# A change to a kernel

A Trainium2 kernel in Tile. Each change is traced through the code before it is run; then its result is given, and at the end why.

## The inputs

From the reference program:

~~~python
kernel_name = 'mk_prb_d1_jaxref_r8_fd708a'
_drawn_inputs = setup_inputs
def setup_inputs(seed: int=0):
    np.random.seed(seed)
    _w = jnp.asarray
    def _L0_attn_setup():
        import jax, jax.numpy as jnp
        import numpy as np
        N_HEADS = 16
        LOCAL_WINDOW = 64
        ROPE_BASE = 10000.0
        def _rotate_half(x):
            x1 = x[..., 0::2]
            x2 = x[..., 1::2]
            return jnp.stack((-x2, x1), axis=-1).reshape(x.shape)
        def _rope_cache(T, hd, dtype):
            half = hd // 2
            inv_freq = 1.0 / ROPE_BASE ** (jnp.arange(half, dtype=dtype) / half)
            t = jnp.arange(T, dtype=dtype)
            freqs = t[:, None] * inv_freq[None, :]
            cos = jnp.repeat(jnp.cos(freqs), 2, axis=-1)
            sin = jnp.repeat(jnp.sin(freqs), 2, axis=-1)
            return (cos, sin)
        key = jax.random.key(seed)
        k1, k2, k3, k4 = jax.random.split(key, 4)
        B, T, C = (2, 256, 128)
        x = jax.random.normal(k1, (B, T, C), dtype=jnp.float32)
        Wqkv = jax.random.normal(k2, (3 * C, C), dtype=jnp.float32) * 0.02
        Wproj = jax.random.normal(k3, (C, C), dtype=jnp.float32) * 0.02
        bproj = jax.random.normal(k4, (C,), dtype=jnp.float32) * 0.02
        return {'x': x, 'Wqkv': Wqkv, 'Wproj': Wproj, 'bproj': bproj}
    _L0_attn_in = _L0_attn_setup()
    def _L0_ffn_setup():
        import jax, jax.numpy as jnp
        import numpy as np
        NUM_EXPERTS = 8
        TOP_K = 2
        D = 128
        H = 4 * D
        B, S = (4, 256)
        key = jax.random.key(seed)
        ks = jax.random.split(key, 8)
        s = 0.02
        return {'x': jax.random.normal(ks[0], (B, S, D), dtype=jnp.float32), 'gate_w': jax.random.normal(ks[1], (NUM_EXPERTS, D), dtype=jnp.float32) * s, 'gate_b': jnp.zeros((NUM_EXPERTS,), dtype=jnp.float32), 'w1': jax.random.normal(ks[2], (NUM_EXPERTS, D, H), dtype=jnp.float32) * s, 'b1': jnp.zeros((NUM_EXPERTS, H), dtype=jnp.float32), 'w2': jax.random.normal(ks[3], (NUM_EXPERTS, H, D), dtype=jnp.float32) * s, 'b2': jnp.zeros((NUM_EXPERTS, D), dtype=jnp.float32)}
    _L0_ffn_in = _L0_ffn_setup()
    _d = {'L0_attn_x': _L0_attn_in['x'], 'L0_attn_Wqkv': _L0_attn_in['Wqkv'], 'L0_attn_Wproj': _L0_attn_in['Wproj'], 'L0_attn_bproj': _L0_attn_in['bproj'], 'L0_ffn_gate_w': _L0_ffn_in['gate_w'], 'L0_ffn_gate_b': _L0_ffn_in['gate_b'], 'L0_ffn_w1': _L0_ffn_in['w1'], 'L0_ffn_b1': _L0_ffn_in['b1'], 'L0_ffn_w2': _L0_ffn_in['w2'], 'L0_ffn_b2': _L0_ffn_in['b2']}
    _x0 = _d['L0_attn_x']
    _d['L0_attn_x'] = jax.random.normal(jax.random.fold_in(jax.random.key(seed), 1), (32, 256, 128), dtype=_x0.dtype)
    del _x0
    return _d
def setup_inputs(seed=0):
    import zlib
    import numpy as np
    out = dict(_drawn_inputs(seed))
    spreads = {'L0_ffn_gate_b': (0.0, 0.1), 'L0_ffn_b1': (0.0, 0.48), 'L0_ffn_b2': (0.0, 0.1)}
    factors = {'L0_attn_Wqkv': 6.39, 'L0_attn_Wproj': 6.27, 'L0_attn_bproj': 2.773}
    for name, (base, spread) in spreads.items():
        noise = np.random.default_rng([zlib.crc32(name.encode()), seed]).standard_normal(out[name].shape)
        drawn = base * np.exp(spread * noise) if base else spread * noise
        out[name] = jnp.asarray(drawn.astype(out[name].dtype))
    for name, factor in factors.items():
        out[name] = (out[name] * factor).astype(out[name].dtype)
    return out
~~~

## The kernel

This version passes the check below. Parts that the changes do not touch are left out, as marked.

~~~python
import math
from contextlib import ExitStack
import numpy as np
import concourse.bass as bass
import concourse.tile as tile
from concourse import mybir
from concourse.masks import make_identity
from concourse._compat import with_exitstack
F32 = mybir.dt.float32
I32 = mybir.dt.int32
BF16 = mybir.dt.bfloat16
AF = mybir.ActivationFunctionType
ALU = mybir.AluOpType
AX = mybir.AxisListType
PSUM = bass.MemoryType.PSUM
P = 128
NH = 16
HD = 8
WIN = 64
T = 256
NE = 8
EPS = 1e-5
ROPE_BASE = 10000.0
NEG = -1.0e30
TB = 512
NT = TB // P
BT = 256
NF, NHB, NHU = 57, 21, 14
NB = NF + NHB
HT = BT // 2
ER = 8192 + HT
NI = NHB - NHU
NG = 4
HB = 64
NR = HB + 12
C_COS = 0
C_SIN = 256
C_HEAD = 512
C_MQ = 516
C_MK = 772
C_PICK = 964
C_PRE = 1220
C_TIE = 1348
C_NUM = 1356
C_BASE = 1364
C_RUN = C_BASE + NE
C_BLK = C_RUN + 17 * NE
C_AT = C_BLK + NB
C_ROW = C_AT + NB
C_VOID = C_ROW + 128
C_ALL = C_VOID + 15
ROW = 130
def constants():
    f = np.float32
    c = np.zeros((P, C_ALL), f)
    p = np.arange(P)
    e = np.arange(NE)
    c[:, C_PRE : C_PRE + P] = p[:, None] < p[None, :]
    c[:, C_TIE : C_TIE + NE] = NE - e
    c[:, C_HEAD : C_HEAD + 4] = (p % 4)[:, None] == np.arange(4)[None, :]
    c[:, C_NUM : C_NUM + NE] = e
    n = np.arange(NB)
    c[:, C_BLK : C_BLK + NB] = np.where(n < NF, n, n - NF)
    c[:, C_AT : C_AT + NB] = np.where(n < NF, BT * n, HT * (n - NF - NHU) + NE * ER)
    c[:, C_ROW : C_ROW + 128] = p[:, None] + P * np.arange(128)[None, :]
    c[:, C_BASE : C_BASE + NE] = ER * e
    c[:, C_RUN : C_RUN + 17 * NE] = np.arange(17 * NE) % 17 > 0
    c[:, C_VOID : C_VOID + 15] = 2 * 8192 + HT * np.arange(15)[None, :] + p[:, None]
    r = (p % HB)[:, None]
    k = np.arange(2 * HB)[None, :]
    ok = (k >= r) & (k <= r + WIN)
    c[:, C_MQ : C_MQ + 2 * HB] = np.where(ok & (k >= HB), f(0), f(NEG))
    c[:, C_MQ + 2 * HB : C_MQ + 4 * HB] = np.where(ok, f(0), f(NEG))
    q = np.arange(HB)[None, :]
    c[:, C_MK : C_MK + HB] = np.where(q >= r, f(0), f(NEG))
    c[:, C_MK + HB : C_MK + 2 * HB] = np.where(q <= r, f(0), f(NEG))
    c[:, C_MK + 2 * HB : C_MK + 3 * HB] = NEG
    for i in range(4):
        at = C_PICK + HB * i
        c[:HB, at : at + HB] = np.eye(HB, dtype=f)
        c[HB + 3 * i : HB + 3 * i + 3, at : at + HB] = 1
    half = HD // 2
    inv = f(1.0) / f(ROPE_BASE) ** (np.arange(half, dtype=f) / f(half))
    freq = np.arange(T, dtype=f)[None, :] * inv[p % 32 // 8][:, None]
    c[:, C_COS : C_COS + T] = np.cos(freq)
    c[:, C_SIN : C_SIN + T] = np.sin(freq) * np.where(p % 8 < 4, f(-1), f(1))[:, None]
    return c, np.zeros((P, 2 * P), f)
@with_exitstack
def tile_layer(
# ... lines 90 to 100 left out
    b2: bass.AP,
    cst: bass.AP,
    zero: bass.AP,
    out: bass.AP,
):
    nc = tc.nc
    B, _, D = x.shape
    H = w1.shape[2]
    NHC = H // P
    NU = B * T // TB
    NN = NU * NT
    GN = NN // NG
    WROW = H + NHC * D + D
    xf = x.rearrange("b t d -> (b t) d")
    of = out.rearrange("b t d -> (b t) d")
    keep = ctx.enter_context(tc.tile_pool(name="keep", bufs=1))
    def kept(name, shape, dtype=F32):
        return keep.tile(shape, dtype, tag=name, name=name)
    EN = mybir.EngineType
# ... lines 120 to 123 left out
    def pool(name, bufs, **kw):
        return pools.enter_context(tc.tile_pool(name=name, bufs=bufs, **kw))
    fixed, work = pool("fixed", 1), pool("work", 2)
# ... lines 127 to 129 left out
    xnp = early.enter_context(tc.tile_pool(name="xnp", bufs=1))
    small = early.enter_context(tc.tile_pool(name="small", bufs=2))
    xns = [xnp.tile([P, NT, ROW], F32, tag=f"xn{u}", name=f"xn{u}") for u in range(NU)]
    raw = ExitStack()
    rawp = raw.enter_context(tc.tile_pool(name="raw", bufs=1))
    ident = kept("ident", [P, P])
    make_identity(nc, ident)
    c = kept("c", [P, C_ALL])
    wqkv_n = rawp.tile([P, 3, D], F32, tag="wqkv_n", name="wqkv_n")
    gw_n = rawp.tile([NE, D], F32, tag="gw_n", name="gw_n")
    wproj_n = rawp.tile([P, D], F32, tag="wproj_n", name="wproj_n")
    gb = kept("gb", [P, NE])
    b1_n = kept("b1_n", [NE, H])
    b2_n = rawp.tile([NE, D], F32, tag="b2_n", name="b2_n")
    bp_n = rawp.tile([NE, D], F32, tag="bp_n", name="bp_n")
# ... lines 145 to 147 left out
    nc.scalar.dma_start(out=b2_n, in_=b2)
    xs = [kept(f"x{u}", [P, NT, D]) for u in range(NU)]
    def load_x(u, tiles=slice(0, NT)):
        at = u * TB
        nc.sync.dma_start(
            out=xs[u][:, tiles, :],
            in_=xf[at + tiles.start * P : at + tiles.stop * P, :].rearrange(
                "(n p) d -> p n d", p=P
            ),
        )
    load_x(0, slice(0, 2))
    nc.sync.dma_start(out=wqkv_n, in_=wqkv.rearrange("(t p) c -> p t c", p=P))
    nc.sync.dma_start(out=c[:, 0:C_MQ], in_=cst[:, 0:C_MQ])
    load_x(0, slice(2, 4))
    nc.sync.dma_start(out=c[:, C_MQ:C_PICK], in_=cst[:, C_MQ:C_PICK])
    load_x(1)
    nc.sync.dma_start(out=c[:, C_PICK:C_ALL], in_=cst[:, C_PICK:C_ALL])
    nc.sync.dma_start(out=wproj_n, in_=wproj)
    def loads_late():
        for u in range(2, NU):
            yield False
            load_x(u)
            if u == 2:
                nc.sync.dma_start(out=b1_n, in_=b1)
    xs_d = tc.dram_tile([NE * ER + NI * HT, ROW], F32, name="xs_d")
    ys_d = tc.dram_tile([2 * B * T + (NE + NI) * HT, D], F32, name="ys_d")
    w_d = tc.dram_tile([NE, P, WROW], F32, name="w_d")
    b2_d = tc.dram_tile([NE, D], F32, name="b2_d")
    cos = c[:, C_COS : C_COS + T].unsqueeze(1).to_broadcast([P, 2, T])
    sin = c[:, C_SIN : C_SIN + T].unsqueeze(1).to_broadcast([P, 2, T])
    wT = kept("wT", [P, 3, D])
    gwT = kept("gwT", [P, NE])
    wpT = kept("wpT", [P, D])
    nhalf = kept("nhalf", [P, NT])
    w_all = kept("w_all", [P, NN, NE])
    goes = kept("goes", [P, 2, NN, 2], I32)
    slot = kept("slot", [P, NN, 2], I32)
    run = kept("run", [P, NE, GN + 1])
    ends = kept("ends", [1, NE], I32)
    exps = kept("exps", [1, 2, NB], I32)
    b1_b = kept("b1_b", [P, NHC, NB])
    ones = kept("ones", [P, P])
    xnT = [kept(f"xnT{u}", [P, TB]) for u in range(NU)]
    def weights(misc):
        pw = misc("pw")
        for t in range(3):
            nc.tensor.transpose(pw[:, t * D : (t + 1) * D], wqkv_n[:, t, :], ident)
        for t in (1, 0):
            natural = pw[:, t * D : (t + 1) * D].rearrange(
                "p (i s d) -> p i d s", i=4, s=4
            )
            nc.vector.tensor_copy(
                wT[:, t, :].rearrange("p (i d s) -> p i d s", i=4, d=HD), natural
            )
        nc.vector.tensor_copy(wT[:, 2, :], pw[:, 2 * D : 3 * D])
    def weights_gates(misc):
        pw2 = misc("pw2")
        nc.tensor.matmul(pw2[:, 0:NE], lhsT=gw_n, rhs=ident[0:NE, 0:NE], start=True, stop=True)
        nc.vector.tensor_copy(gwT, pw2[:, 0:NE])
    def weights_late(misc):
        pw3 = misc("pw3")
        nc.tensor.transpose(pw3[:, 0:D], wproj_n, ident)
        nc.vector.tensor_copy(wpT, pw3[:, 0:D])
        nc.vector.tensor_add(b2_n, b2_n, bp_n)
        nc.sync.dma_start(out=b2_d[:, :], in_=b2_n)
    mq = kept("mq", [P, 2, 2 * HB], BF16)
    unit = kept("unit", [P, P], BF16)
    unit2 = kept("unit2", [P, HB], BF16)
    pick_i = kept("pick_i", [NR, 4, HB], BF16)
    own, nxt, non = (slice(C_MK + HB * n, C_MK + HB * (n + 1)) for n in range(3))
    def masks():
        nc.vector.tensor_copy(
            mq, c[:, C_MQ : C_MQ + 4 * HB].rearrange("p (n k) -> p n k", n=2)
        )
        nc.vector.tensor_copy(unit2[0:HB, :], ident[0:HB, 0:HB])
        nc.vector.tensor_copy(unit2[HB:P, :], ident[HB:P, HB:P])
    def masks_late():
        nc.vector.tensor_copy(unit, ident)
        nc.vector.tensor_copy(
            pick_i, c[0:NR, C_PICK : C_PICK + 4 * HB].rearrange("p (i k) -> p i k", i=4)
        )
    def norm(u, lo=0, hi=NT):
        tiles, nt, name = slice(lo, hi), hi - lo, f"{u}_{lo}"
        st = small.tile([P, NT, 6], F32, tag="st", name=f"st{name}")
        mv = small.tile([P, NT, 2], F32, tag="mv", name=f"mv{name}")
        for n in range(nt):
            if n % 2 == 0:
                yield True
            nc.vector.bn_stats(st[:, n, :], xs[u][:, lo + n, :])
            nc.vector.bn_aggr(mv[:, n, :], st[:, n, :])
        ve = small.tile([P, NT], F32, tag="ve", name=f"ve{name}")
        nc.vector.tensor_scalar_add(ve[:, 0:nt], mv[:, 0:nt, 1], EPS)
        rstd = small.tile([P, NT], F32, tag="rstd", name=f"rstd{name}")
        att.then(
            lambda: nc.gpsimd.tensor_tensor(rstd[:, 0:nt], ve[:, 0:nt], nhalf[:, 0:nt], ALU.pow)
        )
        yield False
        off = small.tile([P, NT], F32, tag="off", name=f"off{name}")
        nc.vector.scalar_tensor_tensor(
            off[:, 0:nt], mv[:, 0:nt, 0], -1.0, rstd[:, 0:nt], ALU.mult, ALU.mult
        )
        xn = xns[u]
        for n in range(nt):
            nc.scalar.activation(
                xn[:, lo + n, 0:D], xs[u][:, lo + n, :], AF.Identity,
                bias=off[:, n : n + 1], scale=rstd[:, n : n + 1],
            )
        yield False
        pt = misc(f"pt{name}")
        for n in range(nt):
            nc.tensor.transpose(pt[:, n * P : (n + 1) * P], xn[:, lo + n, 0:D], ident)
        nc.scalar.copy(xnT[u][:, lo * P : hi * P], pt[:, 0 : nt * P])
        yield False
        pg = misc(f"pg{name}")
        for n in range(nt):
            nc.tensor.matmul(
                pg[:, n * NE : (n + 1) * NE], lhsT=xnT[u][:, (lo + n) * P : (lo + n + 1) * P],
                rhs=gwT, start=True, stop=True,
            )
        nc.vector.tensor_add(
            w_all[:, u * NT + lo : u * NT + hi, :],
            pg[:, 0 : nt * NE].rearrange("p (n e) -> p n e", e=NE),
            gb.unsqueeze(1).to_broadcast([P, nt, NE]),
        )
    def route(g, rt, misc):
        tiles = slice(g * GN, (g + 1) * GN)
        def temp(name, shape, dtype=F32):
            return rt.tile(shape, dtype, tag=name, name=f"{name}_{g}")
        def wide(a):
            return a.unsqueeze(2).to_broadcast([P, GN, NE])
# ... lines 278 to 297 left out
        both = temp("both", [P, GN, NE])
# ... lines 299 to 308 left out
        row = temp("row", [P, GN, NE])
# ... lines 310 to 334 left out
    def blocks(rt, misc):
        yield False
        def temp(name, shape, dtype=F32):
            return rt.tile(shape, dtype, tag=name, name=name)
        after, base = run[:, :, GN], c[:, C_BASE : C_BASE + NE]
        def steps_of(name, more, size):
            n_i = temp(f"{name}_i", [P, NE], I32)
            nc.vector.scalar_tensor_tensor(n_i, after, float(more), base, ALU.add, ALU.subtract)
            nc.vector.tensor_single_scalar(
                n_i, n_i, size.bit_length() - 1, ALU.arith_shift_right
            )
            n = temp(name, [P, NE])
            nc.vector.tensor_copy(n, n_i)
            return n
# ... lines 349 to 351 left out
        def bounds(n, count):
            nc.vector.tensor_tensor_scan(
                f[:, n + 1, :], ones[:, 0:NE], count, 0.0, ALU.mult, ALU.add
            )
            nc.vector.tensor_sub(f[:, n, :], f[:, n + 1, :], count)
# ... lines 357 to 414 left out
    def numbers(u, k):
        nc.gpsimd.tensor_copy(
            xns[u][:, :, D:].bitcast(I32), goes[:, k, u * NT : (u + 1) * NT, :]
        )
    def spread_tile(n, k):
        spread.append(
            nc.gpsimd.indirect_dma_start(
                out=xs_d,
                out_offset=bass.IndirectOffsetOnAxis(ap=slot[:, n, k : k + 1], axis=0),
                in_=xns[n // NT][:, n % NT, :],
                in_offset=None,
            )
        )
    def apart(transfers, name):
        transfers = [t.ins for t in transfers]
        for t in transfers:
            tc.add_to_no_dep_group(name, t)
        for t in transfers:
            tc.declare_no_dep(t, group=name, reason="rows of their own")
    class Attention:
        def __init__(self, us, pools):
            self.us = us
            self.work, self.ps_m, self.ps_y, self.ps_s, fixed = pools
            self.fixed = fixed
            self.vsts, self.kms, self.qms, self.rss = [], [], [], []
            self.qk, self.half = {}, {}
            self.seqs = {}
            self.ended = set()
            self.added = set()
            self.warmed = []
            self.later = []
            self.past = []
        def then(self, work):
            self.later.append(work)
        def flush(self):
            for work in self.later:
                work()
            self.later.clear()
        def clear(self, n):
            fixed = self.fixed
            def put(a, value):
                if n == 0:
                    nc.gpsimd.memset(a, value)
                else:
                    some = ident[:, 0:1].to_broadcast(a.shape)
                    nc.scalar.activation(a, some, AF.Identity, bias=value, scale=0.0)
            vst = fixed.tile([P, 3, 4, 2, 32], F32, tag=f"vst{n}", name=f"vst{n}")
            put(vst.rearrange("p n i o k -> p (n i o k)"), 1.0)
            self.vsts.append(vst)
            if n > 0:
                km = fixed.tile([P, 4, HB + T], F32, tag=f"km{n}", name=f"km{n}")
                put(km.rearrange("p s t -> p (s t)"), 0.0)
                self.kms.append(km)
            qm = fixed.tile([P, 4, T], F32, tag=f"qm{n}", name=f"qm{n}")
            put(qm.rearrange("p s t -> p (s t)"), 0.0)
            self.qms.append(qm)
        def masks(self, n):
            yield False
            fixed = self.fixed
            pair = []
            self.rss.append(pair)
            for o, kinds in enumerate(((own, nxt, own, nxt), (non, own, nxt, own))):
                rs = fixed.tile([NR, 4, T], BF16, tag=f"rs{n}{o}", name=f"rs{n}{o}")
                for j, kind in enumerate(kinds):
                    nc.scalar.copy(
                        rs[0:HB, :, j * HB : (j + 1) * HB],
                        c[0:HB, kind].unsqueeze(1).to_broadcast([HB, 4, HB]),
                    )
                pair.append(rs)
                yield False
        def misc(self, name, dtype=F32):
            return self.ps_m.tile(
                [P, 2048 // mybir.dt.size(dtype)], dtype, tag="misc", name=name
            )
        def project(self, u, t, halves=slice(0, 2), alone=False):
            name = f"{'qk'[t]}{u}_{halves.start}"
            a = self.misc(f"p{name}")
            to = slice(halves.start * T, halves.stop * T)
            nc.tensor.matmul(a[:, to], lhsT=wT[:, t, :], rhs=xnT[u][:, to], start=True, stop=True)
            if (u, t) not in self.half:
                self.half[u, t] = [
                    self.work.tile(
                        [P, 2, T], F32, tag=("qT", "kT")[t], name=f"r{name}", bufs=2 + t
                    ),
                    self.work.tile([P, 2, T], F32, tag="rot", name=f"rot{name}"),
                ]
            ra, rb = (x[:, halves, :] for x in self.half[u, t])
            nc.vector.stream_shuffle(
                rb.rearrange("p b t -> p (b t)"), a[:, to], [n ^ 4 for n in range(32)]
            )
            if alone:
                nc.vector.tensor_mul(rb, rb, sin[:, halves, :])
            else:
                self.then(lambda: nc.gpsimd.tensor_mul(rb, rb, sin[:, halves, :]))
            nc.vector.tensor_mul(
                ra, a[:, to].rearrange("p (b t) -> p b t", t=T), cos[:, halves, :]
            )
        def sum(self, u, t, halves=slice(0, 2)):
            ra, rb = self.half[u, t]
            nc.vector.tensor_add(ra[:, halves, :], ra[:, halves, :], rb[:, halves, :])
            self.qk[u, t] = ra
        def alone(self, z, t, queues=(nc.sync,)):
            a = self.qk[z // 2, t][:, z % 2, :]
            to = (self.qms, self.kms)[t][z % 3]
            at = HB * t
            for s in range(4):
                queues[s % len(queues)].dma_start(
                    out=to[s::4, s, at : at + T], in_=a[s::4, :]
                )
        def alone_first(self):
            a = self.qk[0, 1][:, 0, :]
            for s in range(4):
                nc.scalar.activation(
                    self.kms[0][:, s, HB:], a, AF.Identity,
                    scale=c[:, C_HEAD + s : C_HEAD + s + 1],
                )
        def warm(self, n, tag="sl"):
            ps = self.ps_s.tile([P, 2, 4, P], F32, tag=tag, name=f"warm{len(self.warmed)}")
            self.warmed.append(n)
            some = ident.bitcast(BF16)
            for k in range(n):
                nc.tensor.matmul(
                    ps[:, k % 2, :, :], lhsT=some[:, 0:P],
                    rhs=some[:, 0:P].unsqueeze(1).to_broadcast([P, 4, P]),
                    start=True, stop=True, skip_group_check=True,
                )
        def v(self, z):
            u, t0 = z // 2, z % 2 * T
            pv = self.misc(f"pv{z}")
            for n in range(2):
# ... lines 545 to 548 left out
                )
            for rows, tiles, frm in (
                (slice(0, P), slice(0, 2), slice(0, 2)),
                (slice(0, HB), slice(2, 3), slice(1, 2)),
                (slice(HB, P), slice(2, 3), slice(0, 1)),
            ):
                flat = self.vsts[z % 3][rows, tiles].rearrange("p n i o k -> p (n i o k)")
                step = flat.ap[-1][0]
                n = tiles.stop - tiles.start
                nc.scalar.copy(
                    bass.AP(
                        tensor=flat.tensor, offset=flat.offset,
                        ap=[flat.ap[0], [64 * step, 4 * n], [48 * step, 2], [step, 16]],
                    ),
                    pv[rows, frm.start * P : frm.stop * P].rearrange(
                        "p (i o k) -> p i o k", o=2, k=16
                    ),
                )
        def high(self, z, m, ip):
            q, km = self.qk[z // 2, 0][:, z % 2, :], self.kms[z % 3]
            ps = self.ps_s.tile([P, 2, 4, P], F32, tag="sh", name=f"sh{z}_{m}{ip}")
            def masks():
                for ii in range(2):
                    half = slice(HB * ii, HB * ii + HB)
                    for h in range(2):
                        which = 0 if m == 0 and h == 0 else 1
                        nc.tensor.matmul(
                            ps[HB * h : HB * h + HB, ii, :, :],
                            lhsT=unit2[half, :],
                            rhs=mq[half, which, :].unsqueeze(1).to_broadcast([HB, 4, 2 * HB]),
                            start=True, stop=False, skip_group_check=True,
                        )
            def scores():
                for h in range(2):
                    t = 2 * m + h
                    for ii in range(2):
                        r = slice(32 * (2 * ip + ii), 32 * (2 * ip + ii) + 32)
                        nc.tensor.matmul(
                            ps[HB * h : HB * h + HB, ii, :, :],
                            lhsT=q[r, t * HB : (t + 1) * HB],
                            rhs=km[r, :, t * HB : (t + 2) * HB],
                            start=False, stop=True, skip_group_check=True,
                        )
                        yield
            def drain():
                if (m, ip) == (0, 0):
                    self.seqs[z] = dict(
                        mx=self.work.tile([P, 2, 4, 4], F32, tag="mx", name=f"mx{z}")
                    )
                mx = self.seqs[z]["mx"][:, m, 2 * ip : 2 * ip + 2, :]
                nc.vector.tensor_reduce(mx, ps, AX.X, ALU.max, negate=True)
                self.past.append(mx[0:1, 0, 0:1])
            return masks, scores, drain
        def parts(self, z):
            mx = self.seqs[z]["mx"]
            pc = self.work.tile([P, 2, 4, 4, 3], BF16, tag="pc", name=f"pc{z}")
            at = [pc[:, :, :, :, n].rearrange("p m s i -> p m i s") for n in range(3)]
            rest = self.work.tile([P, 2, 4, 4], F32, tag="rest", name=f"rest{z}")
            nc.vector.tensor_copy(at[0], mx)
            nc.vector.tensor_sub(rest, mx, at[0])
            nc.vector.tensor_copy(at[1], rest)
            nc.vector.tensor_sub(at[2], rest, at[1])
            self.seqs[z]["pc"] = pc
            self.past.append(pc[0:1, 0, 0, 0, 2:3])
        def parts_rows(self, z, both=False):
            pc = self.seqs[z]["pc"]
            pm = self.misc(f"pm{z}", BF16)
            for s in range(4):
                for m in range(2):
                    nc.tensor.transpose(
                        pm[HB:NR, s * T + m * P : s * T + m * P + P],
                        pc[:, m, s, :, :].rearrange("p i n -> p (i n)"), unit,
                    )
            for n, rs in enumerate(self.rss[z % 2]):
                (nc.vector.tensor_copy if both and n else nc.scalar.copy)(
                    rs[HB:NR, :, :], pm[HB:NR, :].rearrange("p (s t) -> p s t", s=4)
                )
        def less(self, z, n, ip, tag="sl"):
            k, qm, rs = self.qk[z // 2, 1][:, z % 2, :], self.qms[z % 3], self.rss[z % 2]
            ps = self.ps_s.tile([P, 2, 4, P], F32, tag=tag, name=f"sl{z}_{n}{ip}")
            def masks():
                for ii in range(2):
                    for e in range(2):
                        nc.tensor.matmul(
                            ps[HB * e : HB * e + HB, ii, :, :],
                            lhsT=pick_i[:, 2 * ip + ii, :],
                            rhs=rs[e][:, :, n * P : (n + 1) * P],
                            start=True, stop=False, skip_group_check=True,
                        )
            def scores():
                does = ((0, 0, 0, P), (1, 1, HB, P)) if n == 0 else (
                    (0, 2, 0, P), (1, 1, 0, HB), (1, 3, HB, P))
                for e, kt, lo, hi in does:
                    for ii in range(2):
                        r = slice(32 * (2 * ip + ii), 32 * (2 * ip + ii) + 32)
                        nc.tensor.matmul(
                            ps[HB * e : HB * e + HB, ii, :, lo:hi],
                            lhsT=k[r, kt * HB : (kt + 1) * HB],
                            rhs=qm[r, :, n * P + lo : n * P + hi],
                            start=False, stop=True, skip_group_check=True,
                        )
                        yield
            def drain():
                pr = self.work.tile([P, 2, 4, P], F32, tag="pr", name=f"pr{z}_{n}{ip}", bufs=3)
                nc.scalar.activation(pr, ps, AF.Exp, scale=1.0 / math.sqrt(HD))
                self.seqs[z]["pr", n, ip] = pr
            return masks, scores, drain
        def values(self, z, n):
            q = self.seqs[z]
            py = self.ps_y.tile([P, 4, P], F32, tag="y", name=f"y{z}_{n}")
            for tile_, lo, hi in ((0, 0, P),) if n == 0 else ((2, 0, HB), (1, HB, P)):
                for o in range(2):
                    for i in range(4):
                        nc.tensor.matmul(
                            py[32 * i : 32 * i + 32, 2 * o : 2 * o + 2, lo:hi],
                            lhsT=self.vsts[z % 3][:, tile_, i, o, :],
                            rhs=q["pr", n, i // 2][:, i % 2, 2 * o : 2 * o + 2, lo:hi],
                            start=True, stop=True, skip_group_check=True,
                        )
            if n == 0:
                q["yt"] = self.work.tile([P, 4, 8, 32], F32, tag="yt", name=f"yt{z}", bufs=1)
# ... lines 670 to 674 left out
        def divide(self, z):
            flat = self.seqs[z]["yt"].rearrange("p s n k -> p (s n k)")
            step = flat.ap[-1][0]
            def view(at, ap):
                return bass.AP(
                    tensor=flat.tensor, offset=flat.offset + at * step,
                    ap=[flat.ap[0]] + [[x * step, y] for x, y in ap],
                )
            rc = self.work.tile([P, 4, 8], F32, tag="rc", name=f"rc{z}")
            nc.vector.reciprocal(rc, view(30, [(248, 4), (32, 8)]))
            yn = self.work.tile([P, 8, 4, HD], F32, tag="yn", name=f"yn{z}", bufs=1)
# ... lines 686 to 690 left out
            yT = self.work.tile([P, T], F32, tag="yT", name=f"yT{z}")
# ... lines 692 to 708 left out
        def out(self, z):
            u, b = z // 2, z % 2
            nc.sync.dma_start(
                out=of[z * T : (z + 1) * T, :].rearrange("(n p) d -> p n d", p=P),
                in_=xs[u][:, 2 * b : 2 * b + 2, :],
            )
# ... lines 715 to 717 left out
            def live(y):
                return first <= y < stop
            def together(*works):
                works = [w for w in works if w is not None]
                for w in works:
                    w[0]()
                going = [w[1]() for w in works]
                while going:
                    going = [g for g in going if next(g, going) is not going]
                for w in reversed(works):
                    w[2]()
            def turn(z, r):
                self.now = z, r
                next(beside, None)
                self.flush()
                self.past.clear()
# ... lines 734 to 783 left out
    att = Attention(list(range(NU)), (work, ps_m, ps_y, ps_s, fixed))
    misc = att.misc
    nc.gpsimd.memset(nhalf, -0.5)
    att.kms.append(fixed.tile([P, 4, HB + T], F32, tag="km0", name="km0"))
# ... lines 788 to 791 left out
    for h in range(2):
        for _ in range(2):
            next(first[h])
        att.flush()
    next(first[0])
    weights(misc)
    att.warm(3)
    next(first[0])
    next(first[1])
    att.warm(2)
    masks()
    att.clear(0)
    att.project(0, 1, sides[0], alone=True)
    att.sum(0, 1, sides[0])
    next(first[1])
    att.alone_first()
    att.project(0, 0, sides[0], alone=True)
    att.sum(0, 0, sides[0])
    att.project(0, 1, sides[1])
    att.flush()
    second = norm(1)
    def opening():
        att.sum(0, 1, sides[1])
        att.project(0, 0, sides[1])
        att.clear(1)
        nc.gpsimd.memset(ones, 1.0)
        for _ in range(3):
            next(second)
        yield
        att.sum(0, 0, sides[1])
        weights_gates(misc)
        for _ in range(2):
            next(second)
        for g in first:
            for _ in g:
                pass
        yield
        masks_late()
        for _ in att.masks(0):
            pass
        att.clear(2)
        weights_late(misc)
        nc.gpsimd.tensor_copy(
            goes[:, :, :, 0], c[:, C_ROW : C_ROW + 2 * NN].rearrange("p (k n) -> p k n", k=2)
        )
        raw.close()
        yield
    def experts():
        with (
            tc.tile_pool(name="wt", bufs=5) as wt,
            tc.tile_pool(name="hid", bufs=2) as hid,
            tc.tile_pool(name="io", bufs=2) as io,
        ):
            def load(b):
                e = nc.sync.value_load(exps[0:1, 0, b : b + 1], min_val=0, max_val=NE - 1)
                n = 2 if b < NF else 1
                end = NE * ER - HT if b < NF else NE * ER + NI * HT
                r = nc.sync.value_load(
                    exps[0:1, 1, b : b + 1], min_val=0, max_val=end - n * P
                )
                x = wt.tile([P, 2, ROW], F32, tag="xg", name=f"xg{b}")[:, 0:n]
                nc.sync.dma_start(
                    out=x, in_=xs_d[bass.ds(r, n * P), :].rearrange("(p n) d -> p n d", n=n)
                )
                w = wt.tile([P, WROW], F32, tag="w", name=f"w{b}")
# ... lines 857 to 860 left out
            def turn(b, x):
                n = x.shape[1]
                pt = misc(f"pxg{b}")[:, 0 : n * P]
                for j in range(n):
                    nc.tensor.transpose(pt[:, j * P : (j + 1) * P], x[:, j, 0:D], ident)
                xT = io.tile([P, BT], F32, tag="xT", name=f"xgT{b}")[:, 0 : n * P]
                nc.vector.tensor_copy(xT, pt)
                at = io.tile([P, 2, 2], I32, tag="at", name=f"at{b}", bufs=4)[:, 0:n]
                nc.vector.tensor_copy(at, x[:, :, D:].bitcast(I32))
                return xT, at
            def up(b, xT, w):
                t = xT.shape[1]
                h = hid.tile([P, NHC, BT], F32, tag="h", name=f"h{b}")[:, :, 0:t]
                for k, tag in ((0, "sh"), (2, "sl")):
                    ph = ps_s.tile([P, 2, 4, P], F32, tag=tag, name=f"ph{b}_{k}").rearrange(
# ... lines 876 to 889 left out
            def down(b, h, w, at):
                m = at.shape[1]
                z = w[:, H : H + NHC * D].rearrange("p (k d) -> p k d", d=D)
                po = ps_y.tile([P, 4, P], F32, tag="y", name=f"po{b}").rearrange(
# ... lines 894 to 901 left out
                y = io.tile([P, 2, D], F32, tag="y", name=f"yg{b}", bufs=4)[:, 0:m]
# ... lines 903 to 942 left out
    def collect(fin):
        def rows(u):
            y = fin.tile([P, 2, NT, D], F32, tag="yc", name=f"yc{u}", bufs=3)
            for k in range(2):
                at = k * B * T + u * TB
                nc.sync.dma_start(
                    out=y[:, k], in_=ys_d[at : at + TB, :].rearrange("(n p) d -> p n d", p=P)
                )
            return y
        ahead = [rows(u) for u in range(3)]
        for _ in range(3):
# ... lines 954 to 965 left out
    def beside():
        yield from opening()
        rt = early.enter_context(tc.tile_pool(name="rt", bufs=1))
        void = rt.tile([P, NE, ROW], F32, tag="void", name="void")
        nc.gpsimd.memset(void, 0.0)
        def fill(first, n):
            at = C_VOID + first
            nc.gpsimd.tensor_copy(void[:, 0:n, D].bitcast(I32), c[:, at : at + n])
        def pack():
            for e in range(NE):
                yield False
                nc.sync.dma_start(out=w_d[e, :, 0:H], in_=w1[e])
                nc.sync.dma_start(
                    out=w_d[e, :, H : H + NHC * D].rearrange("p (k d) -> p k d", d=D),
                    in_=w2[e].rearrange("(k p) d -> p k d", p=P),
                )
                yield False
                nc.sync.dma_start(
                    out=w_d[e, :, H + NHC * D :], in_=b2_d[e : e + 1, :].to_broadcast([P, D])
                )
# ... lines 986 to 1000 left out
        def scatters():
            for g in range(NG):
                while g not in slots:
                    yield
                for n in range(2 * GN):
                    k, tile_ = n // GN, g * GN + n % GN
                    if n % NT == 0:
                        numbers(tile_ // NT, k)
                    nc.gpsimd.tensor_copy(gap, att.past[0] if n % 2 == 0 else att.past[-1])
                    spread_tile(tile_, k)
                    if n % 2:
                        yield
        going = [["norm1", second, False]]
        finished = {"norm0"}
        def begin(name, steps, urgent=False):
            entry = [name, steps, next(steps)]
            going.insert(0, entry) if urgent else going.append(entry)
        def go_on(entry):
            entry[2] = next(entry[1], None)
            if entry[2] is None:
                finished.add(entry[0])
                going.remove(entry)
        rows = NE * ER
        fill(NE, NI)
        spread.append(
            nc.sync.dma_start(
                out=xs_d[rows : rows + NI * HT, :].rearrange("(j p) d -> p j d", p=P),
                in_=void[:, 0:NI],
            )
        )
        transfers = scatters()
        u, g, last = 2, 0, False
        while next(transfers, transfers) is not transfers:
            z, r = att.now
            if (z, r) == (0, 3):
                begin("loads", loads_late())
            if (z, r) == (1, 1):
                begin("masks1", att.masks(1))
            if (z, r) == (3, 0):
                begin("pack", pack())
            room = ((2, 2, 0, 0) if z == 0 else (1, 1, 0, 1) if z % 2 else (2, 1, 0, 1))[r]
            light = [e for e in going if e[2] is False]
            for entry in light:
                go_on(entry)
            while room > 0:
                due = [e for e in going if e[2] is True and e not in light]
                if due:
                    go_on(due[0])
                elif u < NU:
                    begin(f"norm{u}", norm(u))
                    u += 1
                    continue
                else:
                    break
                room -= 1
            if g < NG and all(f"norm{n}" in finished for n in range(NU // NG * (g + 1))):
                begin(f"route{g}", route(g, rt, misc), urgent=True)
                g += 1
            slots.extend(n for n in range(NG) if f"route{n}" in finished and n not in slots)
            if len(slots) == NG and not last:
                begin("blocks", blocks(rt, misc))
                last = True
            if "blocks" in finished and "fills" not in [e[0] for e in going] + list(finished):
# ... lines 1064 to 1070 left out
        yield from collect(late.enter_context(tc.tile_pool(name="fin", bufs=1)))
# ... lines 1072 to 1074 left out
_INS = [
# ... lines 1076 to 1078 left out
_OUTS = [((32, 256, 128), "float32")]
def kernel(**inputs):
# ... lines 1081 to 1087 left out
    for name, a in given.items():
        arrays[f"in_{name}_dram"] = a
        args.append(
            nc.dram_tensor(
# ... lines 1092 to 1094 left out
    for i, (shape, dtype) in enumerate(_OUTS):
        dt = mybir.dt.from_np(np.dtype(dtype))
        args.append(nc.dram_tensor(f"out_{i}_dram", shape, dt, kind="ExternalOutput").ap())
# ... lines 1098 to 1102 left out
~~~

## The check

Each version is built for the chip and then run in the instruction-level simulator with its race detector on. The run must end, and the outputs must be finite and agree with the reference within bounds. A version can fail by a data race, a semaphore race, a deadlock, NaN or inf, wrong values, a read of memory that it has not written, or a refusal by the build. The simulator fills memory that was never written with NaN and refuses most reads of bytes that still belong to an earlier tile. Tile gives a tile its slot at its first write; tiles of one tag take their slots in the order in which the code first writes them, while other ready work may be reordered; a deadlock over slots is found when the kernel is built.

## Change 1, to the kernel above

~~~diff
--- before.py
+++ after.py
@@ -31,18 +31,19 @@
 ER = 8192 + HT
 NI = NHB - NHU
 NG = 4
+Q = 32
+NK = 3 * Q
 HB = 64
-NR = HB + 12
+NR = 99
 C_COS = 0
 C_SIN = 256
 C_HEAD = 512
 C_MQ = 516
-C_MK = 772
-C_PICK = 964
-C_PRE = 1220
-C_TIE = 1348
-C_NUM = 1356
-C_BASE = 1364
+C_MK = 900
+C_PRE = 1412
+C_TIE = 1540
+C_NUM = 1548
+C_BASE = 1556
 C_RUN = C_BASE + NE
 C_BLK = C_RUN + 17 * NE
 C_AT = C_BLK + NB
@@ -66,19 +67,29 @@
     c[:, C_BASE : C_BASE + NE] = ER * e
     c[:, C_RUN : C_RUN + 17 * NE] = np.arange(17 * NE) % 17 > 0
     c[:, C_VOID : C_VOID + 15] = 2 * 8192 + HT * np.arange(15)[None, :] + p[:, None]
-    r = (p % HB)[:, None]
-    k = np.arange(2 * HB)[None, :]
-    ok = (k >= r) & (k <= r + WIN)
-    c[:, C_MQ : C_MQ + 2 * HB] = np.where(ok & (k >= HB), f(0), f(NEG))
-    c[:, C_MQ + 2 * HB : C_MQ + 4 * HB] = np.where(ok, f(0), f(NEG))
-    q = np.arange(HB)[None, :]
-    c[:, C_MK : C_MK + HB] = np.where(q >= r, f(0), f(NEG))
-    c[:, C_MK + HB : C_MK + 2 * HB] = np.where(q <= r, f(0), f(NEG))
-    c[:, C_MK + 2 * HB : C_MK + 3 * HB] = NEG
-    for i in range(4):
-        at = C_PICK + HB * i
-        c[:HB, at : at + HB] = np.eye(HB, dtype=f)
-        c[HB + 3 * i : HB + 3 * i + 3, at : at + HB] = 1
+    r = np.arange(Q)
+    for o in range(2):
+        for g in range(4):
+            j = (g - 2 * o) % 4
+            rows = slice(Q * g, Q * g + Q)
+            for m in range(2):
+                at = C_MQ + NK * (2 * o + m)
+                for d in range(3):
+                    a = np.where(r[None, :] <= r[:, None], f(0), f(NEG)) if d == 0 else (
+                        np.zeros((Q, Q), f)) if d == 1 else (
+                        np.where(r[None, :] >= r[:, None], f(0), f(NEG)))
+                    if 4 * m + j < d:
+                        a = np.full((Q, Q), NEG, f)
+                    c[rows, at + Q * (2 - d) : at + Q * (3 - d)] = a
+                at = C_MK + P * (2 * o + m)
+                for q in range(4 * m, 4 * m + 4):
+                    d = (q - j) % 4
+                    a = np.where(r[None, :] >= r[:, None], f(0), f(NEG)) if d == 0 else (
+                        np.zeros((Q, Q), f)) if d == 1 else (
+                        np.where(r[None, :] <= r[:, None], f(0), f(NEG)))
+                    if d == 3 or q < d:
+                        a = np.full((Q, Q), NEG, f)
+                    c[rows, at + Q * (q - 4 * m) : at + Q * (q - 4 * m + 1)] = a
     half = HD // 2
     inv = f(1.0) / f(ROPE_BASE) ** (np.arange(half, dtype=f) / f(half))
     freq = np.arange(T, dtype=f)[None, :] * inv[p % 32 // 8][:, None]
@@ -159,9 +170,9 @@
     nc.sync.dma_start(out=wqkv_n, in_=wqkv.rearrange("(t p) c -> p t c", p=P))
     nc.sync.dma_start(out=c[:, 0:C_MQ], in_=cst[:, 0:C_MQ])
     load_x(0, slice(2, 4))
-    nc.sync.dma_start(out=c[:, C_MQ:C_PICK], in_=cst[:, C_MQ:C_PICK])
+    nc.sync.dma_start(out=c[:, C_MQ:C_PRE], in_=cst[:, C_MQ:C_PRE])
     load_x(1)
-    nc.sync.dma_start(out=c[:, C_PICK:C_ALL], in_=cst[:, C_PICK:C_ALL])
+    nc.sync.dma_start(out=c[:, C_PRE:C_ALL], in_=cst[:, C_PRE:C_ALL])
     nc.sync.dma_start(out=wproj_n, in_=wproj)
     def loads_late():
         for u in range(2, NU):
@@ -210,21 +221,18 @@
         nc.vector.tensor_copy(wpT, pw3[:, 0:D])
         nc.vector.tensor_add(b2_n, b2_n, bp_n)
         nc.sync.dma_start(out=b2_d[:, :], in_=b2_n)
-    mq = kept("mq", [P, 2, 2 * HB], BF16)
+    mq = kept("mq", [P, 2, 2, NK], BF16)
+    mk = kept("mk", [P, 2, 2, P], BF16)
     unit = kept("unit", [P, P], BF16)
-    unit2 = kept("unit2", [P, HB], BF16)
-    pick_i = kept("pick_i", [NR, 4, HB], BF16)
-    own, nxt, non = (slice(C_MK + HB * n, C_MK + HB * (n + 1)) for n in range(3))
+    ones_b = kept("ones_b", [P, P], BF16)
     def masks():
-        nc.vector.tensor_copy(
-            mq, c[:, C_MQ : C_MQ + 4 * HB].rearrange("p (n k) -> p n k", n=2)
-        )
-        nc.vector.tensor_copy(unit2[0:HB, :], ident[0:HB, 0:HB])
-        nc.vector.tensor_copy(unit2[HB:P, :], ident[HB:P, HB:P])
-    def masks_late():
         nc.vector.tensor_copy(unit, ident)
         nc.vector.tensor_copy(
-            pick_i, c[0:NR, C_PICK : C_PICK + 4 * HB].rearrange("p (i k) -> p i k", i=4)
+            mq, c[:, C_MQ : C_MQ + 4 * NK].rearrange("p (o m k) -> p o m k", o=2, m=2)
+        )
+    def masks_late():
+        nc.vector.tensor_copy(
+            mk, c[:, C_MK : C_MK + 4 * P].rearrange("p (o n q) -> p o n q", o=2, n=2)
         )
     def norm(u, lo=0, hi=NT):
         tiles, nt, name = slice(lo, hi), hi - lo, f"{u}_{lo}"
@@ -436,7 +444,7 @@
             self.us = us
             self.work, self.ps_m, self.ps_y, self.ps_s, fixed = pools
             self.fixed = fixed
-            self.vsts, self.kms, self.qms, self.rss = [], [], [], []
+            self.vsts, self.kms, self.qms, self.rss, self.pcs = [], [], [], [], []
             self.qk, self.half = {}, {}
             self.seqs = {}
             self.ended = set()
@@ -468,20 +476,11 @@
             qm = fixed.tile([P, 4, T], F32, tag=f"qm{n}", name=f"qm{n}")
             put(qm.rearrange("p s t -> p (s t)"), 0.0)
             self.qms.append(qm)
-        def masks(self, n):
-            yield False
-            fixed = self.fixed
-            pair = []
-            self.rss.append(pair)
-            for o, kinds in enumerate(((own, nxt, own, nxt), (non, own, nxt, own))):
-                rs = fixed.tile([NR, 4, T], BF16, tag=f"rs{n}{o}", name=f"rs{n}{o}")
-                for j, kind in enumerate(kinds):
-                    nc.scalar.copy(
-                        rs[0:HB, :, j * HB : (j + 1) * HB],
-                        c[0:HB, kind].unsqueeze(1).to_broadcast([HB, 4, HB]),
-                    )
-                pair.append(rs)
-                yield False
+        def maxima(self, n):
+            pc = self.fixed.tile([P, 2, 4, 4, Q], BF16, tag=f"pc{n}", name=f"pc{n}")
+            nc.gpsimd.memset(pc.rearrange("p m s i n -> p (m s i n)"), 0.0)
+            self.pcs.append(pc)
+            self.rss.append(self.fixed.tile([NR, 4, T], BF16, tag=f"rs{n}", name=f"rs{n}"))
         def misc(self, name, dtype=F32):
             return self.ps_m.tile(
                 [P, 2048 // mybir.dt.size(dtype)], dtype, tag="misc", name=name
@@ -569,24 +568,22 @@
             ps = self.ps_s.tile([P, 2, 4, P], F32, tag="sh", name=f"sh{z}_{m}{ip}")
             def masks():
                 for ii in range(2):
-                    half = slice(HB * ii, HB * ii + HB)
-                    for h in range(2):
-                        which = 0 if m == 0 and h == 0 else 1
+                    for j in range(4):
+                        r = slice(Q * ((j + 2 * ii) % 4), Q * ((j + 2 * ii) % 4) + Q)
                         nc.tensor.matmul(
-                            ps[HB * h : HB * h + HB, ii, :, :],
-                            lhsT=unit2[half, :],
-                            rhs=mq[half, which, :].unsqueeze(1).to_broadcast([HB, 4, 2 * HB]),
+                            ps[Q * j : Q * j + Q, ii, :, 0:NK],
+                            lhsT=unit[r, r],
+                            rhs=mq[r, ii, m, :].unsqueeze(1).to_broadcast([Q, 4, NK]),
                             start=True, stop=False, skip_group_check=True,
                         )
             def scores():
-                for h in range(2):
-                    t = 2 * m + h
+                for j in range(4):
+                    at = m * P + j * Q
                     for ii in range(2):
-                        r = slice(32 * (2 * ip + ii), 32 * (2 * ip + ii) + 32)
+                        r = slice(Q * (2 * ip + ii), Q * (2 * ip + ii) + Q)
                         nc.tensor.matmul(
-                            ps[HB * h : HB * h + HB, ii, :, :],
-                            lhsT=q[r, t * HB : (t + 1) * HB],
-                            rhs=km[r, :, t * HB : (t + 2) * HB],
+                            ps[Q * j : Q * j + Q, ii, :, 0:NK],
+                            lhsT=q[r, at : at + Q], rhs=km[r, :, at : at + NK],
                             start=False, stop=True, skip_group_check=True,
                         )
                         yield
@@ -596,55 +593,64 @@
                         mx=self.work.tile([P, 2, 4, 4], F32, tag="mx", name=f"mx{z}")
                     )
                 mx = self.seqs[z]["mx"][:, m, 2 * ip : 2 * ip + 2, :]
-                nc.vector.tensor_reduce(mx, ps, AX.X, ALU.max, negate=True)
+                nc.vector.tensor_reduce(mx, ps[:, :, :, 0:NK], AX.X, ALU.max, negate=True)
                 self.past.append(mx[0:1, 0, 0:1])
             return masks, scores, drain
         def parts(self, z):
             mx = self.seqs[z]["mx"]
-            pc = self.work.tile([P, 2, 4, 4, 3], BF16, tag="pc", name=f"pc{z}")
+            pc = self.pcs[z % 2]
             at = [pc[:, :, :, :, n].rearrange("p m s i -> p m i s") for n in range(3)]
             rest = self.work.tile([P, 2, 4, 4], F32, tag="rest", name=f"rest{z}")
             nc.vector.tensor_copy(at[0], mx)
             nc.vector.tensor_sub(rest, mx, at[0])
             nc.vector.tensor_copy(at[1], rest)
             nc.vector.tensor_sub(at[2], rest, at[1])
-            self.seqs[z]["pc"] = pc
             self.past.append(pc[0:1, 0, 0, 0, 2:3])
         def parts_rows(self, z, both=False):
-            pc = self.seqs[z]["pc"]
+            pc, rs = self.pcs[z % 2], self.rss[z % 2]
             pm = self.misc(f"pm{z}", BF16)
             for s in range(4):
                 for m in range(2):
                     nc.tensor.transpose(
-                        pm[HB:NR, s * T + m * P : s * T + m * P + P],
-                        pc[:, m, s, :, :].rearrange("p i n -> p (i n)"), unit,
+                        pm[0:NR, s * T + m * P : s * T + m * P + P],
+                        pc[:, m, s, :, :].rearrange("p i n -> p (i n)")[:, 0:NR], unit,
                     )
-            for n, rs in enumerate(self.rss[z % 2]):
-                (nc.vector.tensor_copy if both and n else nc.scalar.copy)(
-                    rs[HB:NR, :, :], pm[HB:NR, :].rearrange("p (s t) -> p s t", s=4)
-                )
+            pm = pm[0:NR, :].rearrange("p (s t) -> p s t", s=4)
+            if both:
+                nc.scalar.copy(rs[:, 0:2], pm[:, 0:2])
+                nc.vector.tensor_copy(rs[:, 2:4], pm[:, 2:4])
+            else:
+                nc.scalar.copy(rs, pm)
         def less(self, z, n, ip, tag="sl"):
             k, qm, rs = self.qk[z // 2, 1][:, z % 2, :], self.qms[z % 3], self.rss[z % 2]
             ps = self.ps_s.tile([P, 2, 4, P], F32, tag=tag, name=f"sl{z}_{n}{ip}")
             def masks():
                 for ii in range(2):
-                    for e in range(2):
+                    for j in range(4):
+                        r = slice(Q * ((j + 2 * ii) % 4), Q * ((j + 2 * ii) % 4) + Q)
                         nc.tensor.matmul(
-                            ps[HB * e : HB * e + HB, ii, :, :],
-                            lhsT=pick_i[:, 2 * ip + ii, :],
-                            rhs=rs[e][:, :, n * P : (n + 1) * P],
+                            ps[Q * j : Q * j + Q, ii, :, :],
+                            lhsT=unit[r, r],
+                            rhs=mk[r, ii, n, :].unsqueeze(1).to_broadcast([Q, 4, P]),
                             start=True, stop=False, skip_group_check=True,
                         )
+                for ii in range(2):
+                    r = slice(Q * (2 * ip + ii), Q * (2 * ip + ii) + 3)
+                    nc.tensor.matmul(
+                        ps[:, ii, :, :], lhsT=ones_b[r, :], rhs=rs[r, :, n * P : (n + 1) * P],
+                        start=False, stop=False, skip_group_check=True,
+                    )
             def scores():
-                does = ((0, 0, 0, P), (1, 1, HB, P)) if n == 0 else (
-                    (0, 2, 0, P), (1, 1, 0, HB), (1, 3, HB, P))
-                for e, kt, lo, hi in does:
+                does = ((0, 0, 3), (1, 1, 4), (2, 2, 4), (3, 3, 4)) if n == 0 else (
+                    (4, 0, 3), (5, 1, 4), (2, 0, 1), (3, 0, 2), (6, 2, 4), (7, 3, 4))
+                for kt, lo, hi in does:
+                    g = kt % 4
                     for ii in range(2):
-                        r = slice(32 * (2 * ip + ii), 32 * (2 * ip + ii) + 32)
+                        r = slice(Q * (2 * ip + ii), Q * (2 * ip + ii) + Q)
                         nc.tensor.matmul(
-                            ps[HB * e : HB * e + HB, ii, :, lo:hi],
-                            lhsT=k[r, kt * HB : (kt + 1) * HB],
-                            rhs=qm[r, :, n * P + lo : n * P + hi],
+                            ps[Q * g : Q * g + Q, ii, :, Q * lo : Q * hi],
+                            lhsT=k[r, kt * Q : (kt + 1) * Q],
+                            rhs=qm[r, :, n * P + Q * lo : n * P + Q * hi],
                             start=False, stop=True, skip_group_check=True,
                         )
                         yield
@@ -815,6 +821,8 @@
         att.project(0, 0, sides[1])
         att.clear(1)
         nc.gpsimd.memset(ones, 1.0)
+        nc.gpsimd.memset(ones_b, 1.0)
+        att.maxima(0)
         for _ in range(3):
             next(second)
         yield
@@ -827,8 +835,7 @@
                 pass
         yield
         masks_late()
-        for _ in att.masks(0):
-            pass
+        att.maxima(1)
         att.clear(2)
         weights_late(misc)
         nc.gpsimd.tensor_copy(
@@ -1034,8 +1041,6 @@
             z, r = att.now
             if (z, r) == (0, 3):
                 begin("loads", loads_late())
-            if (z, r) == (1, 1):
-                begin("masks1", att.masks(1))
             if (z, r) == (3, 0):
                 begin("pack", pack())
             room = ((2, 2, 0, 0) if z == 0 else (1, 1, 0, 1) if z % 2 else (2, 1, 0, 1))[r]
~~~

### Trace

1. Hunks in order.
- Constants: `Q = 32`, `NK = 96`, `NR` 76 → 99; `C_MK = 900`, `C_PRE = 1412`; `C_PICK` goes.
- `constants()`: masks rebuilt as 32×32 blocks.
- Loads of `c` split at `C_PRE`.
- Tiles: `mq [P,2,2,96]`, new `mk`, `ones_b`; `unit2`, `pick_i` go; the `unit` copy moves into `masks()`.
- `self.pcs` added; `masks(n)` becomes `maxima(n)`: fixed `pc{n} [P,2,4,4,32]`, `rs{n} [99,4,256]`.
- `high`: 32×32 PE tiles into `ps` (tag `sh`), 96 columns.
- `parts`, `parts_rows`: fixed `pc`, transposes to `pm[0:99]`, the `both` copy split by `s`.
- `less`: mask matmuls, new `ones_b` matmuls, score matmuls per key block.
- `opening`: `ones_b` memset, `maxima(0)`, `maxima(1)`; `begin("masks1")` removed.

2. Layout of `c`. `C_MQ` 516 + 4·96 = 900 = `C_MK`; 900 + 4·128 = 1412 = `C_PRE`; +128 = 1540; +8 = 1548; +8 = 1556. The three loads cover `0:C_ALL` without gap.

3. Space. Added per partition: `c` 768 B, `mq` 256 B more, `mk` 1024, `ones_b` 256, two `pc` of 2048 B. Removed: two `rs` of 2048 B, `unit2` 128, `pick_i` 512, the work `pc`. Growth is under 2 KiB; the total cannot be formed.

4. Writers before reads. `unit` and `mq` are written in `masks()` ahead of `opening`; `mk` in `masks_late()`, at the place where `pick_i` was made for the same consumer, `less`. `ones_b` and `pc0` are memset on GpSimd in SBUF, which is legal. `pc1` and `rs1` exist earlier than the old `(1, 1)` trigger. `parts` writes columns 0..2 of each 32; the rest is the memset zero. `rs` is fully written by `parts_rows`: `pm` column `s*256 + m*128` covers all 1024 bf16. The removed `masks(n)` took only ScalarE copies into `rs[0:HB]` along, with no explicit waits. The order of calls in `run` is left out.

5. Values in `high`. `ps` is `[P,2,4,128]` fp32: `ii` steps 2048 B, so `ii` is the bank. Output quadrant j holds queries `at = m*128 + 32j`; `km` is padded by 64, so `km[at : at+96]` are keys `at-64 .. at+31`. m=1, j=3: at = 224, ends at 320 = `HB + T`, in range. Mask row group g = (j+2ii)%4; constants invert it with `j = (g - 2o) % 4`. Column block `2-d`: d=0 own keys, allowed k ≤ q; d=2 allowed k ≥ q row, which is key ≥ query − 64; blocks with `4m + j < d` are NEG. This equals the old `k >= r & k <= r + WIN`. Each `start=True` clears only quadrant j of bank ii, and the score adds on the same columns.

6. Values in `less`. Quadrant g holds key block kt with kt%4 = g. For query block q the needed kt are q, q−1, q−2. n=0: kt0 → q0..2, kt1 → q1..3, kt2 → q2,3, kt3 → q3: complete. n=1 (q 4..7): kt4 → q4..6, kt5 → q5..7, kt2 → q4, kt3 → q4,5, kt6 → q6,7, kt7 → q7: complete. Mask d = (q−j)%4: q=4, j=2 gives d=2, rows are keys, allowed query col ≤ key row, correct; d=3 or q<d is NEG. In `values`, n=1, columns 0:64 use V tile 2: rows 0:64 = keys 128..191 (kt4, 5), rows 64:128 = keys 64..127 (kt2, 3); columns 64:128 use tile 1 = kt4..7. Both match the quadrants. `rs` rows 32i..32i+2 hold the three parts for head group i; NR = 96+3 = 99 reaches i=3. The arithmetic is consistent.

7. Do TensorE writes from different row tiles meet in one bank × quadrant? The Trainium skill, "PSUM — Partial Sum Buffer", states that different row tiles may not access one bank at the same time, that software must synchronise them, and that a collision was measured on the same bank × quadrant. The Trainium skill, "TensorE: Matmul & The Clock Gate", states that matmuls on distinct row groups overlap, starting about 4 ns apart, so queue order does not separate them.
Old code: in `high`, masks for bank ii used rows `HB*ii..HB*ii+64` in a 64-row tiling, scores a 32-row tiling; within each phase each bank had one row tile. In old `less`, masks used K=76 from row 0, a full-height tile.
New `high.masks`: bank 0 gets row tiles 0, 32, 64, 96 for j=0..3, back to back, `lhsT=unit[r, r]`, into quadrants 0..3; bank 1 gets 64, 96, 0, 32. Four row tiles write one bank in succession, on separate quadrants. The quoted vendor rule forbids this per bank; the measured error is per quadrant. By itself this is a likely conflict.

8. Same quadrant, `high`, ip=0. Bank 0 quadrant 1 is masked from row tile 32, then scored from row tile `r = 0:32`. Bank 1 quadrant 0 is masked from row tile 64, scored from row tile 32. Last mask: ii=1, j=3, row tile 32, bank 1 quadrant 3. First scores: j=0, bank 0 quadrant 0 and bank 1 quadrant 0. The distance between mask and score on one quadrant is 4 to 11 matmuls, all 32×32 tiles that can be in flight together, since sixteen such tiles pack in one span. No semaphore lies between them.

9. Same quadrant, `less.masks`, ip=0. The eighth mask: ii=1, j=3, r = 32·((3+2)%4) = 32, bank 1 quadrant 3. The seventh: j=2, row tile 0, bank 1 quadrant 2; j=0 and j=1 use row tiles 64 and 96. Then `lhsT=ones_b[r, :]` with K=3, M=128: ii=0 on row tile 0 writes all four quadrants of bank 0, which row tiles 32, 64, 96 wrote; ii=1 on row tile 32 writes all of bank 1, two to five instructions after row tiles 64, 96, 0 wrote quadrants 0..2 there. For ip=1, ii=1 uses row tile 96 two instructions after row tile 32 wrote quadrant 3. These are writes from different row tiles to one bank × quadrant of one tile, on one engine, with queue order only; Tile adds no wait between two such TensorE writes to one tile. The `ones_b` matmul accumulates on the mask, so an overlap would matter.

10. Other new operands. Start partitions are 0/32/64/96 for `unit[r, r]`, `ones_b[r]` and `rs[r]`, and `lhsT` and `rhs` share theirs. Transposes: 99 output partitions from 0, runs of 128 bf16 on aligned words. Output `0:NK` is 4×96 = 384 columns in one bank. With `both`, ScalarE reads `pm[:, 0:2]` and VectorE `pm[:, 2:4]`, both in the one 2 KiB bank; Tile serialises two engines on the same bank within a tensor, which orders them.

11. Weighing. Values, shapes and first writes hold on the printed lines. The row-tile conflict in PSUM arises at the first `high.masks` (per bank) and, on the stricter bank × quadrant reading, at the first mask/score pair or the `ones_b` matmuls in `less`. A refusal at build is possible, as is a pass if the detector treats TensorE queue order as sufficient. The forecast is a PSUM bank conflict reported as a data race.

Verdict before the run: it fails with a data race (chance of passing: 30 in 100).

### Result

The version failed with a data race.

~~~text
PsumBankConflict: PSUM bank conflict (core 0): PE WRITE(sh0_00_276) and the earlier PE WRITE(sh0_00_276) both use PSUM bank 6, partitions 0-31, and nothing orders them: the earlier instruction is PE instruction #52 and engine PE is only synchronized with PE instructions through #41. PSUM collision: two Tensor Engine matmuls from different row tiles (stationary operands at SBUF partitions 64 and 32, tiling mode 32x32) write the same PSUM bank quadrant (partitions 0-31 and 0-31) without ordering. The PE array runs different row tiles of one tiling mode concurrently; on trn2 this is NRT error 1004 (PSUM_COLLISION) at 4 or more fp32 columns per matmul and silently wrong sums at 1-2 columns.
Prior Instruction I-281 :  PE Matmult out=[dt.float32@sh0_00_276_set+512:[[1024, 32], [128, 4], [1, 96]]] in=[dt.bfloat16@mq_175_set+24768:[[384, 32], [0, 4], [1, 96]], dt.bfloat16@unit_177_set+8256:[[128, 32], [1, 32]]] start_tensor_calc=True stop_tensor_calc=False tile_size=(32, 32) tile_position=(64, 0) ldweights=False 
Current Instruction I-286 :  PE Matmult out=[dt.float32@sh0_00_276_set+512:[[1024, 32], [128, 4], [1, 96]]] in=[dt.float32@km0_181_set+40960:[[1280, 32], [320, 4], [1, 96]], dt.float32@rq0_0_265_set+16384:[[512, 32], [1, 32]]] start_tensor_calc=False stop_tensor_calc=True tile_size=(32, 32) tile_position=(32, 0) 
~~~

## Trying a fix

Step 8 found it: I-281 is the ii=1, j=0 mask of `sh0_00` (row tile 64), I-286 its score (row tile 32), both in mode 32x32. Step 9 names the twin in `less`. Masks need one row tile and another tiling mode, as before; full height gives both.

~~~diff
--- before.py
+++ after.py
@@ -569,12 +569,9 @@
             def masks():
                 for ii in range(2):
-                    for j in range(4):
-                        r = slice(Q * ((j + 2 * ii) % 4), Q * ((j + 2 * ii) % 4) + Q)
-                        nc.tensor.matmul(
-                            ps[Q * j : Q * j + Q, ii, :, 0:NK],
-                            lhsT=unit[r, r],
-                            rhs=mq[r, ii, m, :].unsqueeze(1).to_broadcast([Q, 4, NK]),
-                            start=True, stop=False, skip_group_check=True,
-                        )
+                    nc.tensor.matmul(
+                        ps[:, ii, :, 0:NK], lhsT=unit,
+                        rhs=mq[:, 0, m, :].unsqueeze(1).to_broadcast([P, 4, NK]),
+                        start=True, stop=False, skip_group_check=True,
+                    )
             def scores():
                 for j in range(4):
@@ -627,12 +624,9 @@
             def masks():
                 for ii in range(2):
-                    for j in range(4):
-                        r = slice(Q * ((j + 2 * ii) % 4), Q * ((j + 2 * ii) % 4) + Q)
-                        nc.tensor.matmul(
-                            ps[Q * j : Q * j + Q, ii, :, :],
-                            lhsT=unit[r, r],
-                            rhs=mk[r, ii, n, :].unsqueeze(1).to_broadcast([Q, 4, P]),
-                            start=True, stop=False, skip_group_check=True,
-                        )
+                    nc.tensor.matmul(
+                        ps[:, ii, :, :], lhsT=unit,
+                        rhs=mk[:, 0, n, :].unsqueeze(1).to_broadcast([P, 4, P]),
+                        start=True, stop=False, skip_group_check=True,
+                    )
                 for ii in range(2):
                     r = slice(Q * (2 * ip + ii), Q * (2 * ip + ii) + 3)
~~~

With o=0, row group j holds quadrant j's mask, so `unit` lays down all four quadrants of a bank in one 128-row matmul. Every 32-row matmul on that bank, `ones_b` and scores alike, then uses row tile 2ip+ii. The old `less` already passed with a full-height mask before 32-row scores. Mask values stay the same, the other terms being finite products with zero. The unread o=1 copies cost no new space. The remaining risk is a later fault in left-out code that this one hid. Chance of passing: 84 in 100.

The patched version passed the check.

The pass confirms that full-height masks remove the reported pair; the patched version was not run on a chip. The patch cures the fault and gives up the 32×32 mask tiling, leaving the o=1 halves of `mq` and `mk` unread. "Masks need one row tile and another tiling mode" is too strong: another tiling mode suffices, and so does one row tile if it is the scores' own. Step 9's pairs are masks with `ones_b`, not with scores. No run tested the `less` hunk alone.

## Why change 1 failed

TensorE writes from different row tiles of one tiling mode into one bank × quadrant collide, as the message and the Trainium skill, "PSUM — Partial Sum Buffer", say. Before the change, `high` masked through 64-row `unit2[half, :]` and `less` through K=76, a different tiling mode from the 32-row scores, so those pairs fell outside the rule. On a chip, 384 fp32 columns would raise error 1004 when the two overlap.

The trace in hindsight. Step 8 decided it: "Bank 1 quadrant 0 is masked from row tile 64, scored from row tile 32" is the reported pair.

Step 8 is false in "4 to 11 matmuls": within one `high`, masks sit at 4·ii + j and scores at 8 + 2j + ii, a distance of 8 + j − 3·ii, so 5 to 11. The reported pair is at the minimum of 5.

Step 9 is false in "two to five instructions after row tiles 64, 96, 0": those three masks stand five, four and three places before the `ones_b` matmul for ii=1, and the mask two places before it uses row tile 32, the same one. Step 9 also passes over the mask and score pairs of `less`, which are of the same kind as the reported pair. The `ones_b` matmul has M=128, so whether it shares a tiling mode with the 32×32 masks, as the message's rule requires, is not shown.

The result settles the doubts of step 11: the build did not refuse, and queue order is not accepted across row tiles of one tiling mode. The conflict per bank alone from step 7 was not raised, since earlier masks on other quadrants passed. Step 4's order of `mk` before `less` rested on the left-out `run`; the patched version, which still reads `mk`, passed.

To carry over. When a change retiles matmuls that write into one PSUM bank, whether or not they accumulate, list for each bank × quadrant the start partition of `lhsT` and the tile size of every writer. Two different row tiles of the same tiling mode on one bank × quadrant need a wait or an explicit drain between them, another bank or quadrant, a common row tile or a different tiling mode, because TensorE queue order does not separate them.
